# A change to a kernel

A Trainium2 kernel in raw Bass. Each change is traced through the code before it is run; then its result is given, and at the end why.

## The inputs

From the reference program:

~~~python
kernel_name = 'mk_cond_seq_d1_seqx_r2_fb3a59'
~~~

The reference program's inputs, by name, type and shape:

~~~text
x: float32 [4, 1024, 512]
cond_1024: float32 [4, 512]
mask_BxS_bk1: bool [4, 1024]
L0_cond_qkv_w: float32 [1536, 512]
L0_cond_qkv_b: float32 [1536]
L0_cond_proj_w: float32 [512, 512]
L0_cond_proj_b: float32 [512]
L0_cond_fc1_w: float32 [2048, 512]
L0_cond_fc1_b: float32 [2048]
L0_cond_fc2_w: float32 [512, 2048]
L0_cond_fc2_b: float32 [512]
L0_cond_ada_w: float32 [3072, 512]
L0_cond_ada_b: float32 [3072]
~~~

## The kernel

This version passes the check below. Parts that the changes do not touch are left out, as marked.

~~~python
from contextlib import ExitStack
import concourse.bass as bass
from concourse import mybir
F32 = mybir.dt.float32
F32R = mybir.dt.float32r
U8 = mybir.dt.uint8
ALU = mybir.AluOpType
ACT = mybir.ActivationFunctionType
AX_X = mybir.AxisListType.X
B, S, C = 4, 1024, 512
HEADS, HD, HIDDEN = 16, 32, 2048
EPS = 1e-6
P = 128
KT = C // P
TT = S // P
G = C // P
HG = HEADS // G
JT = HIDDEN // G // P
N = 512
HALVES = S // N
# ... lines 21 to 23 left out
MAX_ROW = STACK + 1
# ... lines 25 to 30 left out
Q_PAIR, K_PAIR, V_PAIR = 2, 0, 1
# ... lines 32 to 48 left out
def fillers(n, with_mlp):
    if with_mlp:
        values = [("v", half, k) for half in range(HALVES) for k in range(KT)]
        paired = [("fc2", tt, term) for terms in ((0, 1), (2,)) for tt in range(2) for term in terms]
        slots = list(enumerate(values + paired + [("fc2", tt, term) for tt in range(2, TT) for term in range(3)]))
# ... lines 54 to 60 left out
        for index, (what, half) in enumerate(groups):
# ... lines 62 to 109 left out
def block_kernel(nc, x, cond_t, mask, wqkv, wproj, wfc1, wfc2, proj_b, fc2_b, ada_wt, ada_bt, ada_bg, out):
# ... lines 111 to 113 left out
    with ExitStack() as ctx:
        def sb(name, shape, dt=F32):
            return ctx.enter_context(nc.sbuf_tensor(name, shape, dt))
        def sem(name):
            return ctx.enter_context(nc.semaphore(name))
# ... lines 119 to 122 left out
        mlp_acc = sb("mlp_acc", [P, TT, C])
# ... lines 124 to 159 left out
        ctx.enter_context(nc.sbuf_tensor("h2_region", [P, 2 * KT * S], F32))
# ... lines 161 to 167 left out
        u_hi, u_lo = (u_hi0, u_hi1, u_hi2, u_hi3), (u_lo0, u_lo1, u_lo2, u_lo3)
        ctx.enter_context(nc.sbuf_tensor("big_region", [P, 2 * HG * S], F32))
# ... lines 170 to 173 left out
        ctx.enter_context(nc.sbuf_tensor("w_hi_region", [P, FC1_W], F32))
# ... lines 175 to 179 left out
        ctx.enter_context(nc.sbuf_tensor("w_lo_region", [P, FC1_W + JT], F32))
        (qkv_lo,), (qkv_in,) = in_turn([("qkv_lo", [P, QKV_W], F32R)], [("qkv_in", [P, QKV_W + 3], F32)])
        ctx.enter_context(nc.sbuf_tensor("qkv_region", [P, QKV_W + 3], F32))
        (q_st,), (w2_hi, w2_lo), (_, w2_in) = in_turn(
            [("q_st", [P, HG, S], F32R)],
            [("w2_hi", [P, FC2_W], F32R), ("w2_lo", [P, FC2_W], F32R)],
            [("w2_room", [P, FC2_W], F32R), ("w2_in", [P, FC2_W], F32)],
        )
        ctx.enter_context(nc.sbuf_tensor("q_region", [P, HG * S], F32))
# ... lines 189 to 193 left out
        ctx.enter_context(nc.sbuf_tensor("attn_region", [P, S], F32))
        pair = [ctx.enter_context(nc.psum_tensor(f"pair{i}", [P, S], F32)) for i in range(3)]
        tail = ctx.enter_context(nc.psum_tensor("tail", [P, S], F32))
# ... lines 197 to 219 left out
        even_out = [sem("even1_out"), sem("even2_out")]
# ... lines 221 to 226 left out
        even_split = [sem("h1_even_split"), sem("h2_even_split")]
        odd_split = [sem("h1_odd_split"), sem("h2_odd_split")]
        even_low = [sem("h1_even_low"), sem("h2_even_low")]
        odd_low = [sem("h1_odd_low"), sem("h2_odd_low")]
# ... lines 231 to 274 left out
        proj_full = sem("proj_full")
        proj_added = sem("proj_added")
# ... lines 277 to 283 left out
        u_last_hi = sem("u_last_hi")
        fc2_full = sem("fc2_full")
        fc2_added = sem("fc2_added")
        block = ctx.enter_context(nc.Block())
        def token_tiles(part):
            return slice(0, TT) if part is None else slice(part * TT // 2, (part + 1) * TT // 2)
        def row_block(dram, b):
            return dram[bass.ds(b, 1)].rearrange("o (t p) c -> p (o t) c", p=P)
        ada_late = mlp_acc[:, :, :].rearrange("p (i k) c -> p i k c", i=2)
        def ada(i):
            return ada_late[:, i - 3] if i in (3, 4) else ada_w[:, {0: 0, 1: 1, 2: 2, 5: 3}[i]]
        def stacks(n):
            return (alt_q, alt_k) if isinstance(n, int) and n < G and n % 2 else (q_st, k_st)
        def tail_place(half):
            return tail[:, half * N:(half + 1) * N]
        def norm_place(which, t):
            if which == 1 and t < TT // 2:
                return (tail, pair[Q_PAIR])[t // 2], (t % 2) * N
            return (pair[K_PAIR], pair[V_PAIR])[t % 2], (t // 2 % 2) * N
        def proj_place(tt, at_boundary):
            if at_boundary:
                return (pair[V_PAIR], pair[K_PAIR], tail, pair[V_PAIR])[tt // 2][:, (tt % 2) * N:(tt % 2 + 1) * N]
# ... lines 306 to 313 stand in the diff
        def place(units, what, i):
            return pair[units.index((what, i)) % 3]
        late_row = P // 2
        turns = ((max_cols, max_rows, slice(0, 2 * EARLY_TILES)), (max_cols, max_rows, slice(late_row, late_row + 2 * (TILES - EARLY_TILES))),
                 (den_cols, den_rows, slice(0, 2 * TILES)))
        def at(dram, i):
            return dram[bass.ds(i, 1)].rearrange("o p c -> (o p) c")
        def loops(eng, step):
            for g in range(G - 1):
                step(g, g, None, 0)
            step(G - 1, G - 1, None, 0, ln1=1)
            def batch(b, ln1):
                step(b * G, 0, b * G - G, b, ln2=b - 1)
                with eng.Fori(1, G - 1) as g:
                    step(b * G + g, g, b * G + g - G, b)
                step(b * G + G - 1, G - 1, b * G - 1, b, ln1=ln1, fin=b - 1)
            for b in range(1, B - 1):
                batch(b, b + 1)
            batch(B - 1, None)
        @block.sync
        def _(sp):
# ... lines 335 to 345 left out
            def stack_rows(src, st, part, h, loaded):
                sp.dma_start(st[part * HD:(part + 1) * HD, h, :].bitcast(F32),
                             src[h * HD:(h + 1) * HD, :].bitcast(F32)).then_inc(loaded[h], 16)
# ... lines 349 to 389 left out
            def lone_step(n, ln1):
                if n == 0:
# ... lines 392 to 395 left out
                    sp.wait_ge(even_low[0], TT // 2)
                    sp.wait_ge(odd_low[0], TT // 2)
# ... lines 398 to 423 left out
                if n == G - 1:
                    load_fc1(0, 0)
                    sp.wait_ge(ada_done, 6)
                    sp.dma_start(mlp_acc[:, :, :], fc2_b.broadcast_to((P, TT, C))).then_inc(mlp_acc_loaded, 16)
            def step(n, g, m, b, ln1=None, ln2=None, fin=None):
# ... lines 429 to 433 left out
                if ln2 is not None:
                    sp.wait_ge(proj_added, TT * G * b)
# ... lines 436 to 454 left out
                if ln1 is not None:
                    sp.wait_ge(even_low[0], TT // 2 * (ln1 + 1))
                    sp.wait_ge(odd_low[0], TT // 2 * (ln1 + 1))
# ... lines 458 to 462 left out
                if ln2 is not None and not last_batch:
                    sp.wait_ge(even_low[1], TT // 2 * b)
                    sp.wait_ge(odd_low[1], TT // 2 * b)
                    sp.dma_start(x_next[:, :, :], row_block(x, b + 1)).then_inc(x_loaded, 16)
                if fin is not None:
                    sp.wait_ge(final_ready, b)
                    sp.dma_start(row_block(out, fin), mlp_acc[:, :, :]).then_inc(out_stored, 16)
                    sp.wait_ge(out_stored, 16 * b)
                    sp.dma_start(mlp_acc[:, :, :], fc2_b.broadcast_to((P, TT, C))).then_inc(mlp_acc_loaded, 16)
# ... lines 472 to 484 left out
            for first, end in LAST_STORES:
                sp.wait_ge(final_ready, B - 1 + end)
                sp.dma_start(row_block(out, B - 1)[:, first:end, :], mlp_acc[:, first:end, :]).then_inc(out_stored, 16)
# ... lines 488 to 499 left out
        def _(pool):
# ... lines 501 to 514 left out
            def split_low(part, m, alone=False):
                hi, lo, raw = fc_weights(part, alone)
                for c in range(JT):
                    cols = slice(c * N, (c + 1) * N)
                    pool.wait_ge(w_hi_ready, 2 * JT * m + JT * part + c + 1)
                    nc.gpsimd.tensor_tensor(lo[:, cols], raw[:, cols], hi[:, cols].bitcast(F32), ALU.subtract).then_inc(w_ready, 1)
            def norm_low(which, b, tiles):
                for t in tiles:
                    pool.wait_ge(even_split[which], TT // 2 * b + t // 2 + 1)
                    cols = slice(t * P, (t + 1) * P)
                    nc.gpsimd.tensor_tensor(lows[which][:, :, cols], x_next[:, t, :].rearrange("p (k c) -> p k c", c=P),
                                            highs[which][:, :, cols].bitcast(F32), ALU.subtract).then_inc(even_low[which], 1)
            def qkv_low(chunk):
                cols = slice(chunk * N, (chunk + 1) * N)
                return nc.gpsimd.tensor_tensor(qkv_lo[:, cols], qkv_in[:, cols], qkv_hi[:, cols].bitcast(F32), ALU.subtract)
# ... lines 530 to 552 left out
            def finish(b):
                pool.wait_ge(x1_again, 32 * b)
                pool.wait_ge(fc2_added, TT * G * b)
                for t in range(TT):
                    done = nc.gpsimd.tensor_tensor(mlp_acc[:, t, :], mlp_acc[:, t, :], row2[:, :], ALU.mult)
                done.then_inc(mlp_gated, 1)
                pool.wait_ge(mlp_gated, b)
                for t in range(TT):
                    done = nc.gpsimd.tensor_tensor(mlp_acc[:, t, :], mlp_acc[:, t, :], x_next[:, t, :], ALU.add)
# ... lines 562 to 610 left out
            split_low(1, m, alone=True)
            with pool.Fori(1, G) as g:
                m = g + (B - 1) * G
                split_low(0, m, alone=True)
                split_low(1, m, alone=True)
        def norm_evacuate(eng_is_act, which, b, t):
            for k in range(KT):
                src, o = norm_place(which, t)
                src = src[:, o + k * P:o + (k + 1) * P]
                dst = x_next[:, t, k * P:(k + 1) * P] if eng_is_act else src
                sh = mod[:, 2 * KT * which + k:2 * KT * which + k + 1]
                sc = mod[:, 2 * KT * which + KT + k:2 * KT * which + KT + k + 1]
                if eng_is_act:
                    done = nc.scalar.activation(dst, src, ACT.Identity, bias=sh, scale=sc)
                else:
                    done = nc.vector.tensor_scalar(dst, src, sc, sh, ALU.mult, ALU.add)
            done.then_inc((odd_out if t % 2 else even_out)[which], 1)
        @block.scalar
        def _(act):
# ... lines 630 to 645 left out
                    for t in range(TT)[token_tiles(part)]:
                        nc.scalar.activation(x_next[:, t, :], attn_acc[:, t, :], ACT.Identity, bias=shift[:, t:t + 1],
                                             scale=rstd[:, t:t + 1]).then_inc(norm_ready[1], 1)
                    if part == 0:
                        even_high(1, b, (0, 2))
            def even_high(which, b, tiles):
                for t in tiles:
                    evacuate(which, b, t)
                    act.wait_ge(even_out[which], TT // 2 * b + t // 2 + 1)
                    nc.scalar.activation(highs[which][:, :, t * P:(t + 1) * P],
                                         x_next[:, t, :].rearrange("p (k c) -> p k c", c=P), ACT.Copy).then_inc(even_split[which], 1)
            def gelus(m, alone=False, more=False, n=None, ln1=None, mask_b=None):
                for i in range(JT * HALVES):
                    j, half = i % JT, i // JT
                    act.wait_ge(fc1_full, JT * HALVES * m + i + 1)
                    if i == 1 and not alone:
                        for h in range(HG):
                            act.wait_ge(q_loaded[h], 16 * 3 * (n + 1))
                    if i == 2 and not alone:
                        act.wait_ge(k_lo_ready, n + 1)
# ... lines 666 to 672 stand in the diff
                    nc.scalar.activation(src, src, ACT.Gelu_apprx_tanh, bias=bias).then_inc(u_hi_ready, 1)
                    if ln1 is not None and i in EVEN1_AFTER:
                        even_high(0, ln1, (EVEN1_AFTER[i],))
                    if more and i == V_SPLIT_AFTER:
                        v_weights_high(n + 1)
                    c = i - (1 if alone else JT + 1)
                    if 0 <= c < (JT if alone else 2 if mask_b is None else 0):
                        fc2_high(m, c, alone)
                    if mask_b is not None and i == 0:
                        mask_rows_of_head(mask_b, 0)
            def v_weights_high(n):
                act.wait_ge(wqkv_loaded, 16 * (n + 1))
                nc.scalar.activation(qkv_hi[:, 2 * N:3 * N], qkv_in[:, 2 * N:3 * N], ACT.Copy).then_inc(v_w_hi_ready, 1)
            def fc1_high(m):
                act.wait_ge(raw_loaded, 16 * (m + 1))
                for c in range(JT):
                    cols = slice(c * N, (c + 1) * N)
                    nc.scalar.activation(w_hi[:, cols], w_in[:, cols], ACT.Copy).then_inc(w_hi_ready, 1)
            def mask_rows_of_head(b, h):
                act.wait_ge(mask_loaded, 16 * (b + 1))
# ... lines 693 to 695 left out
            def fc2_high(m, c, alone=False):
                hi, _, raw = fc_weights(1, alone)
                cols = slice(c * N, (c + 1) * N)
                act.wait_ge(chunk_loaded[c], 16 * (m + 1))
                nc.scalar.activation(hi[:, cols], raw[:, cols], ACT.Copy).then_inc(w_hi_ready, 1)
# ... lines 701 to 715 left out
            def lone_start(n, ln1):
# ... lines 717 to 725 left out
                nc.scalar.activation(v_tok[:, :, :].rearrange("p t c -> p (t c)"), pair[V_PAIR][:, :], ACT.Copy).then_inc(v_ready, 1)
# ... lines 727 to 734 left out
            def step(n, g, m, b, ln1=None, ln2=None, fin=None):
# ... lines 736 to 758 left out
                for t in range(TILES):
# ... lines 760 to 763 left out
                    dst = place(units, "score", t)
                    act.wait_ge(neg_max_ready, TILES * n + t + 1)
                    nc.scalar.activation(dst[:, :], dst[:, :], ACT.Exp, bias=neg_max[:, t:t + 1],
# ... lines 767 to 785 left out
            gelus((B - 1) * G, alone=True)
            with act.Fori(1, G) as g:
                m = g + (B - 1) * G
                fc1_high(m)
                gelus(m, alone=True)
        @block.vector
        def _(dve):
# ... lines 793 to 801 left out
            def modulation(which):
                vecs = slice(2 * KT * which, 2 * KT * (which + 1))
                for b in range(B):
                    last = nc.vector.tensor_tensor(mod_all[:, b, vecs],
                                                   tail[:, 0:NMOD * B].rearrange("p (f b) -> p b f", b=B)[:, b, vecs],
                                                   ada_bias[:, vecs], ALU.add)
                last.then_inc(mod_step, 1)
# ... lines 809 to 818 left out
            def pick_mod(which, b, part=None):
                if not known(b, 0):
                    dve.wait_ge(even_out[which], TT // 2 * b)
# ... lines 822 to 825 left out
            def variance1(b):
                dve.wait_ge(x_loaded, 16 * b + 16)
                for t in range(TT):
                    last = nc.vector.bn_stats(bn6[:, t, :], x_next[:, t, :])
                last.then_inc(norm_step, 1)
                dve.wait_ge(norm_step, 3 * b + 1)
                for t in range(TT):
                    last = nc.vector.bn_aggr(mean_var[:, t, :], bn6[:, t, :])
                last.then_inc(var_ready[0], 1)
# ... lines 835 to 844 left out
            def add_and_variance2(n, b, part):
# ... lines 846 to 848 left out
                for i, t in enumerate(ts):
                    add_projection(ts[i + 1:i + 2], n, b, True)
                    dve.wait_ge(proj_added, TT * n + t + 1)
                    last = nc.vector.bn_stats(bn6[:, t, :], attn_acc[:, t, :])
                last.then_inc(norm2_stats, 1)
                dve.wait_ge(norm2_stats, 2 * b + part + 1)
                pick_mod(1, b, part)
                for t in ts:
                    last = nc.vector.bn_aggr(mean_var[:, t, :], bn6[:, t, :])
                last.then_inc(var_ready[1], 1)
            def scale_and_shift2(b, part):
                ts = token_tiles(part)
                index = 2 * b + part
                dve.wait_ge(std_ready[1], index + 1)
                nc.vector.reciprocal(rstd[:, ts], std[:, ts]).then_inc(norm2_rstd, 1)
                dve.wait_ge(norm2_rstd, index + 1)
                nc.vector.scalar_tensor_tensor(out=shift[:, ts], in0=mean_var[:, ts, 0], scalar=-1.0, in1=rstd[:, ts],
                                               op0=ALU.mult, op1=ALU.mult).then_inc(norm2_shift, 1)
            def last_projection_and_norm2(n, b):
                add_and_variance2(n, b, 0)
                add_projection((TT // 2,), n, b, True)
                scale_and_shift2(b, 0)
                add_and_variance2(n, b, 1)
            def odd_high(which, b, tiles):
                def full(t):
                    src, o = norm_place(which, t)
                    return src[:, o:o + N].rearrange("p (k c) -> p k c", c=P)
                for t in tiles:
                    dve.wait_ge(norm_t[which], TT * b + t + 1)
                    norm_evacuate(False, which, b, t)
                for t in tiles:
                    dve.wait_ge(odd_out[which], TT // 2 * b + t // 2 + 1)
                    nc.vector.tensor_copy(highs[which][:, :, t * P:(t + 1) * P], full(t)).then_inc(odd_split[which], 1)
                for t in tiles:
                    cols = slice(t * P, (t + 1) * P)
                    dve.wait_ge(odd_split[which], TT // 2 * b + t // 2 + 1)
                    nc.vector.tensor_tensor(lows[which][:, :, cols], full(t), highs[which][:, :, cols].bitcast(F32),
                                            ALU.subtract).then_inc(odd_low[which], 1)
            def odd_h2(b, tiles):
                dve.wait_ge(mod_ready[1], 2 * b + 2)
                odd_high(1, b, tiles)
            def qk_weights_high(n):
                dve.wait_ge(wqkv_loaded, 16 * n + 16)
                nc.vector.tensor_scalar(qkv_in[:, 0:N], qkv_in[:, 0:N], SCALE, None, ALU.mult)
                nc.vector.tensor_scalar(qkv_in[:, QKV_W:QKV_W + 1], qkv_in[:, QKV_W:QKV_W + 1], SCALE, None, ALU.mult).then_inc(wq_scaled, 1)
                nc.vector.tensor_copy(qkv_hi[:, N:2 * N], qkv_in[:, N:2 * N])
                dve.wait_ge(wq_scaled, n + 1)
                nc.vector.tensor_copy(qkv_hi[:, 0:N], qkv_in[:, 0:N]).then_inc(qk_w_hi_ready, 1)
            def v_weights_high(n):
                nc.vector.tensor_copy(qkv_hi[:, 2 * N:3 * N], qkv_in[:, 2 * N:3 * N]).then_inc(v_w_hi_ready, 1)
            variance1(0)
            normalize1(0)
            qk_weights_high(0)
            v_weights_high(0)
            dve.wait_ge(ada_done, 2)
            modulation(0)
            pick_mod(0, 0)
            dve.wait_ge(mod_ready[0], 1)
            odd_high(0, 0, (1, 3))
            odd_high(0, 0, (5, 7))
# ... lines 909 to 926 stand in the diff
            def add_projection(tiles, n, b, at_boundary=False, beside_scores=False):
                dve.wait_ge(acc_ready, b + 1)
                for tt in tiles:
                    dve.wait_ge(proj_full, TT * n + tt + 1)
# ... lines 931 to 939 stand in the diff
                cols = slice(half * N, (half + 1) * N)
                dve.wait_ge(qkv_full, 2 * HALVES * n + HALVES * i + half + 1)
                nc.vector.scalar_tensor_tensor(out=dst[:, cols], in0=src,
                                               scalar=qkv_in[:, QKV_W + i:QKV_W + i + 1], in1=mask_u8[:, cols],
                                               op0=ALU.add, op1=ALU.mult).then_inc(ready, 1)
            def mask_q_or_k(n, i):
                for half in range(HALVES):
                    mask_half(n, i, half, pair[(Q_PAIR, K_PAIR)[i]][:, half * N:(half + 1) * N])
            def step(n, g, m, b, ln1=None, ln2=None, fin=None):
                if known(n, 0):
                    mask_q_or_k(n, 0)
                    mask_q_or_k(n, 1)
                    dve.wait_ge(v_t, 1)
                    nc.vector.tensor_copy(v_tok[:, :, :].rearrange("p t c -> p (t c)"), pair[V_PAIR][:, :]).then_inc(v_ready, 1)
                    dve.wait_ge(ada_done, 3)
                    gate_row(0)
                    gated_bias_row()
                    dve.wait_ge(ada_done, 4)
                    gate_row(1)
                    qk_weights_high(1)
                    v_weights_high(1)
                elif m is None and ln1 is not None:
                    pick_mod(0, ln1)
                    dve.wait_ge(mod_ready[0], ln1 + 1)
                    odd_high(0, ln1, (1, 3))
                    odd_high(0, ln1, (5, 7))
                if m is not None:
                    if ln2 is not None:
                        dve.wait_ge(mask_loaded, 16 * (b + 1))
                    mask_q_or_k(n, 0)
                    if ln2 is not None:
                        last_projection_and_norm2(n - 1, ln2)
                    if ln1 is not None:
                        pick_mod(0, ln1)
                    mask_half(n, 1, 0, pair[K_PAIR][:, 0:N])
                    if ln2 is None:
                        mask_half(n, 1, 1, pair[K_PAIR][:, N:2 * N])
                    dve.wait_ge(v_t, n + 1)
                    nc.vector.tensor_copy(v_tok[:, :, :].rearrange("p t c -> p (t c)"), pair[V_PAIR][:, :]).then_inc(v_ready, 1)
                    if not known(g, 0):
                        add_projection(range(TT), n - 1, b)
                    if ln1 is not None:
                        normalize1(ln1)
                    if ln2 is not None:
                        odd_h2(ln2, (1, 3))
                        scale_and_shift2(ln2, 1)
                        mask_half(n, 1, 1, pair[K_PAIR][:, N:2 * N])
                        odd_h2(ln2, (5, 7))
                    if ln1 is not None:
                        dve.wait_ge(mod_ready[0], ln1 + 1)
                if m is not None:
                    u_low(m, False, ln1)
                    dve.wait_ge(mlp_acc_loaded, 16 * b)
                more = not (known(b, B - 1) and known(g, G - 1))
                due = fillers(n, m is not None)[1]
                units = query_units() + key_units()
                def max_split(i, first, end):
                    base = turns[i][2].start
                    high, low = slice(base, base + end - first), slice(base + end - first, base + 2 * (end - first))
                    dve.wait_ge(neg_max_ready, TILES * n + end)
                    nc.vector.tensor_copy(max_cols[:, high].bitcast(F32R), neg_max[:, first:end]).then_inc(stat_step, 1)
                    dve.wait_ge(stat_step, 4 * n + i + 1)
                    nc.vector.tensor_tensor(max_cols[:, low], neg_max[:, first:end], max_cols[:, high], ALU.subtract).then_inc(stat_ready, 1)
                def turned_out(i):
                    _, rows, which = turns[i]
                    if i == 0:
                        dve.wait_ge(consts_ready, 2)
                        if not known(n, 0):
                            dve.wait_ge(den_loaded, 16 * n)
# ... lines 1009 to 1013 left out
                def filled(t):
                    for what, i in due.get(t, ()):
                        if what == "fc2":
                            fc2_add(m, i, i % 2)
# ... lines 1018 to 1054 left out
                    qk_weights_high(n + 1)
                if known(n, 0) or ln2 is not None and not known(b, B - 1):
                    variance1(b + 1)
                if known(n, 1):
                    normalize1(1)
                dve.wait_ge(den_bc_ready, n + 1)
                dve.wait_ge(wproj_gated, n + 1)
                if known(g, 0):
                    dve.wait_ge(acc_ready, b + 1)
                if fin is not None:
                    dve.wait_ge(mlp_gated, b)
                for half in range(HALVES):
                    cols = slice(half * N, (half + 1) * N)
                    dve.wait_ge(probs_used, HALVES * TT * n + HALVES * (TT - 1) + half + 1)
                    nc.vector.tensor_tensor(attn_ch[:, cols], tail[:, cols], den_bc[:, cols], ALU.mult).then_inc(attn_ready, 1)
            loops(dve, step)
            last_projection_and_norm2(B * G - 1, B - 1)
            odd_h2(B - 1, (1, 3))
            scale_and_shift2(B - 1, 1)
            odd_h2(B - 1, (5, 7))
            with dve.Fori(0, G - 1) as g:
# ... lines 1076 to 1086 stand in the diff
                nc.vector.tensor_tensor(mlp_acc[:, tt, :], mlp_acc[:, tt, :], attn_acc[:, tt, :], ALU.add).then_inc(final_ready, 1)
        @block.tensor
        def _(pe):
            pe.wait_ge(silu_ready, 1)
            sl = silu[:, :].rearrange("p (k b) -> p k b", b=B)
            def modulate_column(i, f):
                if f == 0:
                    pe.wait_ge(ada_loaded[i], 16)
                col = ((i if i < 2 else i - 1) * KT + f) * B
                for k in range(KT):
                    last = nc.tensor.matmul(tail[:, col:col + B], ada(i)[:, k, f * P:(f + 1) * P], sl[:, k, :],
                                            start=k == 0, stop=k == KT - 1)
                if f == KT - 1:
                    last.then_inc(ada_done, 1)
            def modulate_row(i, k, half):
                if k == 0:
                    pe.wait_ge(ada_loaded[i], 16)
                last = nc.tensor.matmul(tail_place(half)[0:B, :], sl[:, k, :], ada(i)[:, k, :], start=k == 0, stop=k == KT - 1)
                if k == KT - 1:
                    last.then_inc(ada_done, 1)
            def transpose_tile(which, b, t):
                src = x_next
                dst, o = norm_place(which, t)
                pe.wait_ge(norm_ready[which], TT * b + t + 1)
                if which == 0 and t >= 4:
                    out_sem = odd_low if t % 2 else even_out
                    pe.wait_ge(out_sem[which], TT // 2 * b + t // 2 - 1)
# ... lines 1114 to 1124 stand in the diff
                    if a == 2 and h2_lo_at is not None:
                        pe.wait_ge(even_low[1], h2_lo_at)
                        pe.wait_ge(odd_low[1], h2_lo_at)
                    for k in range(KT):
                        last = nc.tensor.matmul(dst, w[:, (j * KT + k) * P:(j * KT + k + 1) * P], h[:, k, half * N:(half + 1) * N],
                                                start=a == 0 and k == 0, stop=a == 2 and k == KT - 1)
                last.then_inc(fc1_full, 1)
            def fc2_piece(m, tt, term):
                if term == 0:
                    if tt >= 2:
                        pe.wait_ge(fc2_added, TT * m + tt - 1)
                    if tt == 0:
                        pe.wait_ge(u_ready, JT * HALVES * m + JT)
                        pe.wait_ge(w_hi_ready, 2 * JT * (m + 1))
                    if tt == TT // 2:
                        pe.wait_ge(u_ready, JT * HALVES * (m + 1))
                if tt == 0 and term == 2:
                    pe.wait_ge(w_ready, 2 * JT * (m + 1))
                fc2_term(tt, term, *((u_lo, w_hi), (u_hi, w_hi), (u_hi, w_lo))[term], tt % 2)
            def three_terms(dst, i, half, k):
                cols = slice((i * KT + k) * P, (i * KT + k + 1) * P)
                w_low = qkv_lo[:, cols]
                for a, (w, h) in enumerate(((w_low, h1_hi), (qkv_hi[:, cols], h1_hi), (qkv_hi[:, cols], h1_lo))):
                    last = nc.tensor.matmul(dst, w, h[:, k, half * N:(half + 1) * N],
                                            start=k == 0 and a == 0, stop=k == KT - 1 and a == 2)
                return last
            def v_piece(n, half, k, place):
                if k == 0:
                    pe.wait_ge(v_w_ready, n + 1)
                last = three_terms(tail_place(place), 2, half, k)
                if k == KT - 1:
                    last.then_inc(v_full, 1)
            def query_or_key_piece(i, half, k, dst):
# ... lines 1158 to 1166 stand in the diff
            def fc2_alone(m):
                pe.wait_ge(fc2_added, TT * m)
                pe.wait_ge(w_ready, 2 * JT * (m + 1))
                pe.wait_ge(u_ready, JT * HALVES * m + JT)
                for tt in range(TT):
                    if tt >= 2:
# ... lines 1173 to 1181 stand in the diff
                    full = tail_place(tail_half(n + 1, "proj", tt)) if beside_scores else proj_place(tt, at_boundary)
                    nc.tensor.matmul(full, attn_ch[:, tt * P:(tt + 1) * P],
                                     w_proj[:, :], start=True, stop=True).then_inc(proj_full, 1)
            def query_or_key(place, half):
                for k in range(KT):
                    query_or_key_piece((Q_PAIR, K_PAIR).index(place), half, k, pair[place][:, half * N:(half + 1) * N])
            def last_projection(n):
                pe.wait_ge(wproj_gated, n + 1)
                for tt in range(TT):
                    if tt >= 6:
                        pe.wait_ge(proj_added, TT * n + tt - 5)
                    project(n, (tt,), at_boundary=True)
            for i in range(2):
                for f in range(KT):
                    modulate_column(i, f)
            pe.wait_ge(consts_ready, 2)
            for t in range(TT):
                transpose_tile(0, 0, t)
            pe.wait_ge(qk_w_ready, 1)
            pe.wait_ge(even_low[0], TT // 4)
            pe.wait_ge(odd_low[0], TT // 4)
            def step(n, g, m, b, ln1=None, ln2=None, fin=None):
                if known(n, 0):
                    query_or_key(Q_PAIR, 0)
                    pe.wait_ge(even_low[0], TT // 2)
                    pe.wait_ge(odd_low[0], TT // 2)
                if m is not None or known(n, 0):
                    query_or_key(Q_PAIR, 1)
                if ln2 is not None:
                    last_projection(n - 1)
                    pe.wait_ge(proj_added, TT * (n - 1) + 4)
                if m is not None or known(n, 0):
                    query_or_key(K_PAIR, 0)
                    if ln2 is None:
                        query_or_key(K_PAIR, 1)
# ... lines 1217 to 1221 left out
                if ln2 is not None:
                    pe.wait_ge(proj_added, TT * n)
                for t in range(TT):
                    last = nc.tensor.transpose(pair[V_PAIR][:, t * P:(t + 1) * P], v_ch[:, t * P:(t + 1) * P], ident[:, :])
                last.then_inc(v_t, 1)
# ... lines 1227 to 1230 left out
                if m is not None and not known(g, 0):
                    pe.wait_ge(q_full_ready, HALVES * (n + 1))
                    pe.wait_ge(wproj_gated, n)
                    for tt in range(TT):
                        if tt == 2:
                            pe.wait_ge(v_ready, n + 1)
                        if tt >= 4:
                            pe.wait_ge(proj_added, TT * n - TT + tt - 3)
                        project(n - 1, (tt,))
                if ln2 is not None:
# ... lines 1241 to 1243 left out
                    query_or_key(K_PAIR, 1)
                    pe.wait_ge(k_full_ready, HALVES * (n + 1))
                    pe.wait_ge(v_ready, n + 1)
                    for odd in range(2):
                        pe.wait_ge((even_split, odd_split)[odd][1], TT // 2 * ln2 + TT // 4)
                if m is not None:
                    pe.wait_ge(attn_ready, HALVES * n)
                    pe.wait_ge(proj_added, TT * n - 2)
                    for i in range(JT * HALVES):
                        if ln2 is not None and i == JT:
                            pe.wait_ge(even_low[1], TT // 2 * b)
                            pe.wait_ge(odd_low[1], TT // 2 * b)
                        fc1(m, i, h2_lo_at=TT // 2 * ln2 + TT // 4 if ln2 is not None and i == 0 else None)
# ... lines 1257 to 1259 left out
                        if ln1 is not None:
                            if i == 0:
                                pe.wait_ge(k_full_ready, HALVES * (n + 1))
                                pe.wait_ge(proj_added, TT * n)
# ... lines 1264 to 1269 left out
                for which, ln in ((0, ln1), (1, ln2)):
                    if ln is not None:
                        pe.wait_ge(even_out[which], TT // 2 * ln + TT // 2)
# ... lines 1273 to 1281 left out
                if m is not None and not known(g, 0):
                    pe.wait_ge(proj_added, TT * n)
# ... lines 1284 to 1289 left out
                def weigh(kt, half):
                    if half == 0:
                        if kt == 0:
                            if m is not None:
                                pe.wait_ge(fc2_added, TT * (m + 1))
                            elif n > 0:
                                pe.wait_ge(proj_added, TT * n)
                            pe.wait_ge(v_ch_ready, HALVES * (n + 2) if more else HALVES * (n + 1))
                        pe.wait_ge(exp_done, 2 * TILES * n + TILES + keys_through(kt))
                    for h in range(HG):
                        last = nc.tensor.matmul(tail[h * HD:(h + 1) * HD, half * N:(half + 1) * N],
# ... lines 1301 to 1303 left out
                    last.then_inc(probs_used, 1)
                def free_half(what, i):
# ... lines 1306 to 1310 left out
                    if earlier == "proj":
                        pe.wait_ge(proj_added, TT * (n - 1) + j + 1)
# ... lines 1313 to 1316 left out
                def fill(t):
                    for what, i, part in at.get(t, ()):
# ... lines 1319 to 1333 left out
                        elif more:
                            if m is not None and part == 0:
                                pe.wait_ge(u_ready, JT * HALVES * (m + 1) - 1 + i)
                            if ln1 is not None and part == 0:
                                pe.wait_ge(even_low[0], TT // 2 * ln1 + TT // 4 * (i + 1))
                                pe.wait_ge(odd_low[0], TT // 2 * ln1 + TT // 4 * (i + 1))
                            v_piece(n + 1, i, part, half)
                for p, (what, i) in enumerate(units):
# ... lines 1342 to 1351 left out
                    if p == Q_PAIR and m is not None:
                        pe.wait_ge(u_ready, JT * HALVES * m + JT + 2)
                    if p == V_PAIR:
                        for which, ln in ((0, ln1), (1, ln2)):
                            if ln is not None:
                                pe.wait_ge(odd_low[which], TT // 2 * ln + TT // 2)
                    if p == V_PAIR and m is None:
                        pe.wait_ge(v_ready, n + 1)
                    dst = pair[p % 3]
                    if what == "score":
# ... lines 1362 to 1365 left out
                        for half in range(HALVES):
                            last = nc.tensor.matmul(dst[:, half * N:(half + 1) * N], stacks(n)[0][0:MAX_ROW, h, qt * P:(qt + 1) * P],
                                                    stacks(n)[1][0:MAX_ROW, h, half * N:(half + 1) * N], start=True, stop=True)
                        last.then_inc(score_full, 1)
                        fill(i)
                    elif what == "turn":
                        pe.wait_ge(stat_ready, 3 * n + i + 1)
                        nc.tensor.transpose(dst[:, 0:P], turns[i][0][:, :], ident[:, :]).then_inc(stat_turned, 1)
                    elif what == "key":
                        kt, h = KEY_ORDER[i]
                        if i == 0:
                            pe.wait_ge(rows_loaded[0], 16 * (n + 1))
                        if kt == 0 and h == EARLY:
                            pe.wait_ge(rows_loaded[1], 16 * (n + 1))
                        for half in range(HALVES):
                            last = nc.tensor.matmul(dst[:, half * N:(half + 1) * N], stacks(n)[1][0:MAX_ROW + 2, h, kt * P:(kt + 1) * P],
                                                    stacks(n)[0][0:MAX_ROW + 2, h, half * N:(half + 1) * N], start=True, stop=True)
                        last.then_inc(score_t_full, 1)
                        if weighed_after(i) is not None:
                            weigh(*weighed_after(i))
                    else:
                        pe.wait_ge(den_loaded, 16 * (n + 1))
                        for half in range(HALVES):
                            last = nc.tensor.matmul(dst[:, half * N:(half + 1) * N], head_sel[:, :], den_row[:, half * N:(half + 1) * N],
                                                    start=True, stop=True)
                        last.then_inc(den_spread, 1)
                if more and (m is not None or n == G - 1):
                    pe.wait_ge(qk_w_ready, n + 2)
                    pe.wait_ge(exp_done, 2 * TILES * n + TILES + Q_EARLY_AFTER)
                    query_or_key(Q_PAIR, 0)
                for half in range(HALVES):
# ... lines 1397 to 1421 stand in the diff
    import numpy as np
    import concourse.bacc as bacc
    from concourse.bass_utils import run_bass_kernel_spmd
    def rows(a):
        return np.ascontiguousarray(a)
    def wrapped(a):
        return np.concatenate([a, a[:1]], axis=0)
    qkv = np.asarray(L0_cond_qkv_w).reshape(3, G, P, KT, P).transpose(1, 4, 0, 3, 2).reshape(G, P, QKV_W)
    qkv_b = np.asarray(L0_cond_qkv_b).reshape(3, G, P).transpose(1, 2, 0)
    fc1 = np.asarray(L0_cond_fc1_w).reshape(G, JT, P, KT, P).transpose(0, 4, 1, 3, 2).reshape(G, P, FC1_W)
    fc1_b = np.asarray(L0_cond_fc1_b).reshape(G, JT, P).transpose(0, 2, 1)
    fc2 = np.asarray(L0_cond_fc2_w).reshape(C, G, JT, P).transpose(1, 3, 2, 0).reshape(G, P, FC2_W)
    ada = np.asarray(L0_cond_ada_w).reshape(6, C, KT, P).transpose(0, 3, 2, 1)
    ada_b = np.asarray(L0_cond_ada_b).reshape(6, KT, P)
    arrays = {
        "x": rows(x),
        "cond_t": rows(np.asarray(cond_1024).reshape(B, KT, P).transpose(2, 1, 0).reshape(P, KT * B)),
        "mask": rows(mask_BxS_bk1),
        "wqkv": rows(wrapped(np.concatenate([qkv, qkv_b], axis=2))),
        "wproj": rows(np.asarray(L0_cond_proj_w).T.reshape(G, P, C)),
        "wfc1": rows(wrapped(np.concatenate([fc1, fc1_b], axis=2))),
# ... lines 1443 to 1455 left out
~~~

## The check

Each version is built for the chip and then run in the instruction-level simulator with its race detector on. The run must end, and the outputs must be finite and agree with the reference within bounds. A version can fail by a data race, a semaphore race, a deadlock, NaN or inf, wrong values, a read of memory that it has not written, or a refusal by the build. The simulator fills memory that was never written with NaN and refuses most reads of bytes that still belong to an earlier tile.

## Change 1, to the kernel above

~~~diff
--- before.py
+++ after.py
@@ -306,8 +306,8 @@
             return pair[(Q_PAIR, V_PAIR)[tt // 2 % 2]][:, (tt % 2) * N:(tt % 2 + 1) * N]
         def fc_weights(part, alone):
             return (w2_hi, w2_lo, w2_in) if part and alone else (w_hi, w_lo, w_in)
-        def fc1_place(i, alone):
-            of = (pair[Q_PAIR], pair[K_PAIR] if alone else tail)[i % 4 // 2]
+        def fc1_place(i):
+            of = (pair[Q_PAIR], tail)[i % 4 // 2]
             return of[:, (i % 2) * N:(i % 2 + 1) * N]
         highs, lows = (h1_hi, h2_hi), (h1_lo, h2_lo)
         spare_row = k_st[:, 0, 0:C].bitcast(F32)
@@ -666,7 +666,7 @@
                     if i == 3 and not alone:
                         for h in range(HG):
                             act.wait_ge(k_loaded[h], 16 * 3 * (n + 1))
-                    src = fc1_place(i, alone)
+                    src = fc1_place(i)
                     bias = w_in[:, FC1_W + j:FC1_W + j + 1]
                     if alone or i < JT * HALVES - 1:
                         nc.scalar.activation(u_hi[j][:, half * N:(half + 1) * N], src, ACT.Gelu_apprx_tanh, bias=bias)
@@ -909,18 +909,18 @@
             def u_last_high(m):
                 i = JT * HALVES - 1
                 dve.wait_ge(u_hi_ready, JT * HALVES * (m + 1))
-                nc.vector.tensor_copy(u_hi[JT - 1][:, N:2 * N], fc1_place(i, False)).then_inc(u_last_hi, 1)
+                nc.vector.tensor_copy(u_hi[JT - 1][:, N:2 * N], fc1_place(i)).then_inc(u_last_hi, 1)
             def u_last_low(m):
                 i = JT * HALVES - 1
                 dve.wait_ge(u_last_hi, m + 1)
-                nc.vector.tensor_tensor(u_lo[JT - 1][:, N:2 * N], fc1_place(i, False), u_hi[JT - 1][:, N:2 * N].bitcast(F32),
+                nc.vector.tensor_tensor(u_lo[JT - 1][:, N:2 * N], fc1_place(i), u_hi[JT - 1][:, N:2 * N].bitcast(F32),
                                         ALU.subtract).then_inc(u_ready, 1)
             def u_low(m, alone=False, ln1=None):
                 for i in range(JT * HALVES if alone else JT * HALVES - 1):
                     j, half = i % JT, i // JT
                     cols = slice(half * N, (half + 1) * N)
                     dve.wait_ge(u_hi_ready, JT * HALVES * m + i + 1)
-                    nc.vector.tensor_tensor(u_lo[j][:, cols], fc1_place(i, alone), u_hi[j][:, cols].bitcast(F32),
+                    nc.vector.tensor_tensor(u_lo[j][:, cols], fc1_place(i), u_hi[j][:, cols].bitcast(F32),
                                             ALU.subtract).then_inc(u_ready, 1)
                     if ln1 is not None and i in ODD1_AFTER:
                         odd_high(0, ln1, (ODD1_AFTER[i],))
@@ -931,9 +931,9 @@
                     full = tail_place(tail_half(n + 1, "proj", tt)) if beside_scores else proj_place(tt, at_boundary)
                     nc.vector.tensor_tensor(attn_acc[:, tt, :], full,
                                             attn_acc[:, tt, :], ALU.add).then_inc(proj_added, 1)
-            def fc2_add(m, tt, half):
+            def fc2_add(m, tt, half, alone=False):
                 dve.wait_ge(fc2_full, TT * m + tt + 1)
-                nc.vector.tensor_tensor(mlp_acc[:, tt, :], tail[:, half * N:(half + 1) * N], mlp_acc[:, tt, :],
+                nc.vector.tensor_tensor(mlp_acc[:, tt, :], (pair[K_PAIR] if alone else tail)[:, half * N:(half + 1) * N], mlp_acc[:, tt, :],
                                         ALU.add).then_inc(fc2_added, 1)
             def mask_half(n, i, half, src):
                 dst, ready = ((qf, q_full_ready), (kf, k_full_ready))[i]
@@ -1076,11 +1076,11 @@
                 m = g + (B - 1) * G
                 u_low(m, alone=True)
                 for tt in range(TT):
-                    fc2_add(m, tt, tt % 2)
+                    fc2_add(m, tt, tt % 2, True)
             u_low(B * G - 1, alone=True)
             dve.wait_ge(x1_again, 32 * (B - 1) + 16)
             for tt in range(TT):
-                fc2_add(B * G - 1, tt, tt % 2)
+                fc2_add(B * G - 1, tt, tt % 2, True)
                 dve.wait_ge(fc2_added, TT * (B * G - 1) + tt + 1)
                 nc.vector.tensor_tensor(mlp_acc[:, tt, :], mlp_acc[:, tt, :], spare_row, ALU.mult).then_inc(mlp_gated, 1)
                 dve.wait_ge(mlp_gated, B + tt)
@@ -1114,11 +1114,11 @@
                 for k in range(KT):
                     last = nc.tensor.transpose(dst[:, o + k * P:o + (k + 1) * P], src[:, t, k * P:(k + 1) * P], ident[:, :])
                 last.then_inc(norm_t[which], 1)
-            def fc1(m, i, alone=False, h2_lo_at=None):
+            def fc1(m, i, h2_lo_at=None):
                 j, half = i % JT, i // JT
                 if i >= 4:
                     pe.wait_ge(u_ready, JT * HALVES * m + i - 3)
-                dst = fc1_place(i, alone)
+                dst = fc1_place(i)
                 if i < JT:
                     pe.wait_ge(w_ready, 2 * JT * m + j + 1)
                 for a, (w, h) in enumerate(((w_lo, h2_hi), (w_hi, h2_hi), (w_hi, h2_lo))):
@@ -1158,9 +1158,9 @@
                 last = three_terms(dst, i, half, k)
                 if k == KT - 1:
                     last.then_inc(qkv_full, 1)
-            def fc2_term(tt, term, u, w, half):
+            def fc2_term(tt, term, u, w, half, alone=False):
                 for j in range(JT):
-                    last = nc.tensor.matmul(tail[:, half * N:(half + 1) * N], u[j][:, tt * P:(tt + 1) * P],
+                    last = nc.tensor.matmul((pair[K_PAIR] if alone else tail)[:, half * N:(half + 1) * N], u[j][:, tt * P:(tt + 1) * P],
                                             w[:, j * C:(j + 1) * C], start=term == 0 and j == 0, stop=term == 2 and j == JT - 1)
                 if term == 2:
                     last.then_inc(fc2_full, 1)
@@ -1173,9 +1173,9 @@
                         pe.wait_ge(fc2_added, TT * m + tt - 1)
                     if tt == TT // 2:
                         pe.wait_ge(u_ready, JT * HALVES * (m + 1))
-                    fc2_term(tt, 0, u_hi, w2_hi, tt % 2)
-                    fc2_term(tt, 1, u_hi, w2_lo, tt % 2)
-                    fc2_term(tt, 2, u_lo, w2_hi, tt % 2)
+                    fc2_term(tt, 0, u_hi, w2_hi, tt % 2, True)
+                    fc2_term(tt, 1, u_hi, w2_lo, tt % 2, True)
+                    fc2_term(tt, 2, u_lo, w2_hi, tt % 2, True)
             def project(n, tiles, at_boundary=False, beside_scores=False):
                 for tt in tiles:
                     pe.wait_ge(attn_ready, HALVES * n + tt // (TT // HALVES) + 1)
@@ -1397,25 +1397,25 @@
                     weigh(TT - 1, half)
             loops(pe, step)
             last_projection(B * G - 1)
-            pe.wait_ge(proj_added, TT * G * B)
-            for t in range(TT):
+            m = (B - 1) * G
+            for t in range(TT // 2):
                 transpose_tile(1, B - 1, t)
-            def fc1_alone(m, tiles):
-                for i in tiles:
-                    fc1(m, i, alone=True)
-            m = (B - 1) * G
-            pe.wait_ge(even_low[1], TT // 2 * (B - 1) + TT // 4)
-            pe.wait_ge(odd_low[1], TT // 2 * (B - 1) + TT // 4)
-            fc1_alone(m, range(JT // 2))
-            pe.wait_ge(even_out[1], TT // 2 * B)
-            fc1_alone(m, range(JT // 2, JT))
-            pe.wait_ge(even_low[1], TT // 2 * B)
-            pe.wait_ge(odd_low[1], TT // 2 * B)
-            fc1_alone(m, range(JT, JT * HALVES))
+            for split in (even_split, odd_split):
+                pe.wait_ge(split[1], TT // 2 * (B - 1) + TT // 4)
+            for i in range(JT * HALVES):
+                if i == JT:
+                    pe.wait_ge(even_low[1], TT // 2 * B)
+                    pe.wait_ge(odd_low[1], TT // 2 * B)
+                fc1(m, i, h2_lo_at=TT // 2 * (B - 1) + TT // 4 if i == 0 else None)
+                if i < 2:
+                    pe.wait_ge(proj_added, TT * G * B)
+                    for t in range(2 * i + 4, 2 * i + 6):
+                        transpose_tile(1, B - 1, t)
             fc2_alone(m)
             with pe.Fori(1, G) as g:
                 m = g + (B - 1) * G
-                fc1_alone(m, range(JT * HALVES))
+                for i in range(JT * HALVES):
+                    fc1(m, i)
                 fc2_alone(m)
 def kernel(x, cond_1024, mask_BxS_bk1, L0_cond_qkv_w, L0_cond_qkv_b, L0_cond_proj_w, L0_cond_proj_b,
            L0_cond_fc1_w, L0_cond_fc1_b, L0_cond_fc2_w, L0_cond_fc2_b, L0_cond_ada_w, L0_cond_ada_b):
~~~

### Trace

**Step 1. The hunks in order.**
1. `fc1_place` loses `alone`: i%4 in {0,1} → `pair[Q_PAIR]` halves, {2,3} → `tail` halves. `pair[K_PAIR]` is dropped.
2. The gelus source follows that place.
3. `u_last_high`, `u_last_low` and `u_low` follow it.
4. `fc2_add` gains `alone`, which reads `pair[K_PAIR]` instead of `tail`.
5. The two tail-end DVE calls pass True.
6. `fc1` loses `alone`. `h2_lo_at` becomes the second optional argument.
7. `fc2_term` gains `alone` and then writes `pair[K_PAIR]`.
8. `fc2_alone` passes True three times.
9. The PE ending transposes tiles 0..3, waits on the split semaphores, runs fc1 i=0, waits `proj_added`, transposes 4,5, runs fc1 i=1, transposes 6,7, then runs the rest. The wait `proj_added >= TT*G*B` moves from before the first transpose to after fc1 i=0.

**Step 2. Places.** Each `pair` and `tail` is [128,1024] F32, so 4 KiB and two banks per partition. A half of 512 fp32 is exactly one bank. New operands are PSUM outputs of matmul or ACT and single PSUM inputs of DVE or ACT, all fp32. `fc2_add` has one PSUM input, with `mlp_acc` in SBUF. All are legal.

**Step 3. Do fc1 and fc2 clash when alone?** fc1 uses Q and tail, fc2 uses K. For m=12, `fc1(m, i)` with i=4..7 waits `u_ready` 96+i-3 = 97..100, which frees the same place used by i-4. In `fc2_alone`, tt=0 writes K[0:N] and tt=2 waits `fc2_added >= 96+1`, so tile 0 has been read. At tt=4 comes `u_ready >= 104`. The next m=13 writes Q at i=0, after all u_low reads of m=12. Its `fc2_alone` begins with `fc2_added >= 104`. m=15 works the same way, with 120 and 128. No clash here.

**Step 4. Do both sides agree on K?** All `fc2_term` calls in `fc2_alone` have True, and both DVE calls in the ending have True. `fc2_piece` calls without it, matching `fc2_add(m, i, i % 2)`. The start and stop flags are unchanged per bank.

**Step 5. K as a norm place against fc2.** norm tiles 4 and 6 lie in K, 5 and 7 in V. Before i=4, PE waits `even_low[1] >= 16` and `odd_low[1] >= 16`. Even tiles leave PSUM through ACT before `even_out`, then the split, then the low. fc2 on K is later, so it is ordered.

**Step 6. fc1 over tiles 0..3.** Norm tiles 0,1 are in tail and 2,3 in Q. fc1 i=0 writes Q[0:N], tile 2's place. `even_split[1] >= 14` follows tile 2's evacuation. Odd tiles stay in PSUM until `lows` is computed. i=1 writes Q[N:2N], tile 3's place, and comes after i=0's a==2 wait `odd_low[1] >= 14`. i=2 and i=3 in tail are covered by the same waits. The rhs of half 0 is tokens 0..511, tiles 0..3, so the values exist.

**Step 7. Transposes 4..7.** They write K and V, which held projections 2,3 and then 6,7 (0,1 earlier). The wait `proj_added >= 128` now stands before tile 4, so these are free. DVE issues odd_h2 (1,3) before `scale_and_shift2(B - 1, 1)`, and PE needs only tiles 0..3 for that. No cycle shows on DVE.

**Step 8. Can ACT and PE block each other?** fc1 i=0 waits `w_ready >= 97`, which needs ACT's `fc1_high(12)` and Pool. If ACT performed even_high of tiles 4,6 first, a cycle would arise. ACT's lines 767 to 785 and Pool's 562 to 610 are left out, so this stays undecided.

**Step 9. Transposes 0..3 without the moved wait.** `last_projection(15)` places tt by `(pair[V_PAIR], pair[K_PAIR], tail, pair[V_PAIR])[tt // 2]`: 0,1 in V; 2,3 in K; 4,5 in tail; 6,7 in V. Its own waits are `proj_added >= 120+tt-5` for tt=6,7, so 121 and 122. That proves only tiles 0 and 1 added. Next, `transpose_tile(1, 3, t)` waits only `norm_ready[1] >= 24+t+1`, since its second wait is for `which == 0`. Tile 0 writes tail[0:N], which held projection 4. Tile 1 writes tail[N:2N], which held projection 5. Does `norm_ready` imply those were read?

**Step 10. DVE order.** `last_projection_and_norm2` runs `add_and_variance2(n, b, 0)`, then `add_projection((TT // 2,), ...)`, then `scale_and_shift2(b, 0)`, then `add_and_variance2(n, b, 1)`. Part 0 adds up to tile 3, and the explicit call adds tile 4. So projection 4 is read before the shift of part 0, and the FIFO DVE plus `norm2_shift` covers transpose 0.

Projection 5 is different. It is added inside part 1 by `add_projection(ts[i + 1:i + 2], ...)` with ts = 4..7 and i=0, after `norm2_shift` reached 7. ACT needs only part 0's rstd and shift to write `x_next` tiles 0 and 1 and raise `norm_ready[1]` to 26. The printed ACT loop covers `token_tiles(part)`, so tiles 0..3 for part 0. Its preceding waits are in 630 to 645, left out, but nothing printed ties part 0 to part 1's add.

**Step 11. Any other path for tile 5?** The PE waits before transpose 1 are 122 on `proj_added` and 26 on `norm_ready[1]`, whereas tile 5's read raises `proj_added` to 126. `attn_ready` predates both. Tile 5's matmul is earlier on PE, but its DVE read is not ordered before the transpose. In the batch step a `proj_added >= TT * n` wait stands ahead of the corresponding point. At the end it now comes after fc1 i=0. So PE's transpose write and DVE's `scalar` read of tail[N:2N] share a bank and all quadrants with no ordering. The Trainium skill's PSUM page says a TensorE write with a VectorE read in one bank and quadrant at once is a collision, and that semaphores must guard by bank.

**Step 12. Correction and other tiles.** The add in step 11 is a `tensor_tensor`, not a scalar form; the place read is the same. Transposes 2 and 3 go to Q, which no boundary projection uses.

**Step 13. Weighing.** The new fc1 and fc2 places hold together. The uncovered access is transpose 1 into tail[N:2N] against the DVE add of projection 5. Timing may usually put the add first, but no wait does, and a race detector looks at that. The possible ACT cycle rests on unseen lines and ranks below. Forecast: a data race is expected.

Verdict before the run: it fails with a data race (chance of passing: 17 in 100).

### Result

The version failed with a data race.

~~~text
PsumBankConflict: PSUM bank conflict (core 0): PE WRITE(tail) and the earlier DVE READ(tail) both use PSUM bank 7, partitions 0-31, and nothing orders them: the earlier instruction is DVE instruction #1567 and engine PE is only synchronized with DVE instructions through #1566.
Prior Instruction I-7920 : DVE TensorTensor wait:S[proj_full]>=126 out=[dt.float32@attn_acc_set+2560:[[4096, 128], [1, 512]]] in=[dt.float32@tail_set+512:[[1024, 128], [1, 512]], dt.float32@attn_acc_set+2560:[[4096, 128], [1, 512]]] op=AluOpType.add  update:S[proj_added]++1
Current Instruction I-16312 :  PE Matmult wait:S[norm2_ready]>=26 out=[dt.float32@tail_set+512:[[1024, 128], [1, 128]]] in=[dt.float32@ident_set:[[128, 128], [1, 128]], dt.float32@x_next_set+512:[[4096, 128], [1, 128]]] start_tensor_calc=True stop_tensor_calc=True is_transpose=True tile_size=(128, 128) tile_position=(0, 0) 
~~~

## Trying a fix

Steps 10 and 11 found this: PE's transpose 1, waiting only `norm2_ready` >= 26, writes tail bank 7 while DVE #1567 still reads projection 5. A repair can supply `proj_added` >= 126 before that write; one wait ahead of the loop covers both tail halves.

~~~diff
--- before.py
+++ after.py
@@ -1399,4 +1399,5 @@
             last_projection(B * G - 1)
             m = (B - 1) * G
+            pe.wait_ge(proj_added, TT * (B * G - 1) + 6)
             for t in range(TT // 2):
                 transpose_tile(1, B - 1, t)
~~~

The count 120 + 6 = 126 is reached by the add of projection 5, so both tail halves are read before the transposes. DVE reaches that add without any of these transposes, and the old wait for 128 stood at the same place, so this wait brings no new cycle. The remaining risk is hidden behind the race: `fc1` i=0 now precedes transposes 4 to 7, and the left-out ACT and Pool order could deadlock there. Chance of passing: 72 in 100.

The patched version passed the check.

The run confirms that the wait for 126 removes the conflict and that no deadlock lay behind it; the patched version was not run on a chip. It cures the fault and keeps the change. Transpose 0 needs only 125, so its overlap with the add of projection 5 is given up. The cause's "still reads" overstates the message, which calls the DVE read earlier and unordered. No other printed place needs mending.

## Why change 1 failed

The rule is that accesses by TensorE and VectorE to one PSUM bank and quadrant must be ordered by semaphores, directly or through a chain of waits; here the write must come after the read of the projection that it overwrites. The rule comes from the message and the Trainium skill's PSUM page. Before the change, `pe.wait_ge(proj_added, TT * G * B)`, which is 128, stood ahead of all the transposes. On a chip, the two could collide, with an error and wrong data, or projection 5 could be overwritten before its add (not run).

The trace in hindsight. Steps 9 to 11 decided it: they set the remaining waits of 122 and 26 against the add that reaches 126.

Step 11 is false in "DVE's `scalar` read": the read is a `tensor_tensor` with `ALU.add`, as step 12 corrects. Step 1, item 6 is also false: `h2_lo_at` was the second optional argument of `fc1` and becomes its only one. This changes nothing, because the calls that give it use its name.

Step 8 left a possible ACT and PE cycle open on left-out lines. The failing run stopped before settling it, but the patched version keeps fc1 i=0 ahead of transposes 4 to 7 and passes, so the cycle is absent there. The pass likewise fits steps 3 to 7 on the new Q, K and tail places. Step 10's view of ACT's earlier waits rested on left-out lines; the message bears it out.

To carry over. When a semaphore wait is moved past PE writes into PSUM, list the earlier tenants of each bank those writes touch and compare the count of each tenant's last read with the waits that remain; a wait on newly computed input need not cover that read.
